# A change to a kernel

A Trainium2 kernel in raw Bass. Each change is traced through the code before it is run; then its result is given, and at the end why.

## The inputs

From the reference program:

~~~python
kernel_name = 'mk_adj_resnorm_d2_adj_r2_b460ab'
_drawn_inputs = setup_inputs
def setup_inputs(seed: int=0):
    np.random.seed(seed)
    _w = jnp.asarray
    def _rec_inputs():
        import jax
        import jax.numpy as jnp
        _gk = jax.random.key(seed)
        x = -0.0002928 + 1 * jax.random.normal(jax.random.fold_in(_gk, 1), (8, 1024, 128), jnp.float32)
        _a = jax.random.bernoulli(jax.random.fold_in(_gk, 2), 0.00195312, (8, 1024, 1024))
        _a = jnp.logical_or(_a, jnp.swapaxes(_a, -1, -2))
        _a = jnp.logical_or(_a, jnp.eye(1024, dtype=bool))
        _af = _a.astype(jnp.float32)
        _af = _af * jax.random.uniform(jax.random.fold_in(_gk, 3), (8, 1024, 1024), jnp.float32, 0.05, 1)
        adj = _af
        return (x, adj)
    x, adj = _rec_inputs()
    def _L0_gnn_setup():
        import jax, jax.numpy as jnp
        import numpy as np
        EPS = 1e-05
        N_LAYERS_TOTAL = 4
        key = jax.random.key(seed)
        ks = jax.random.split(key, 6)
        B, N, C = (16, 1024, 128)
        x = jax.random.normal(ks[0], (B, N, C), dtype=jnp.float32)
        adj = jax.random.uniform(ks[1], (B, N, N), dtype=jnp.float32)
        W = jax.random.normal(ks[2], (N_LAYERS_TOTAL, C, C), dtype=jnp.float32) * (1.0 / np.sqrt(C))
        b = jnp.zeros((N_LAYERS_TOTAL, C), dtype=jnp.float32)
        gamma = jnp.ones((N_LAYERS_TOTAL, C), dtype=jnp.float32)
        beta = jnp.zeros((N_LAYERS_TOTAL, C), dtype=jnp.float32)
        return {'x': x, 'adj': adj, 'W': W, 'b': b, 'gamma': gamma, 'beta': beta}
    _L0_gnn_all = _L0_gnn_setup()
    _L0_gnn_in = {k: v for k, v in _L0_gnn_all.items() if k in ('W', 'b', 'gamma', 'beta')}
    del _L0_gnn_all
    def _L1_gnn_setup():
        import jax, jax.numpy as jnp
        import numpy as np
        B, T, IN_CH, OUT_CH = (4, 256, 128, 128)
        NEG_INF = -1e+22
        key = jax.random.key(seed)
        kx, ka, kq, kk, kp = jax.random.split(key, 5)
        x = jax.random.normal(kx, (B, T, IN_CH), dtype=jnp.float32)
        adj = jax.random.normal(ka, (B, T, T), dtype=jnp.float32)
        s_qk = float(np.sqrt(6.0 / (IN_CH + OUT_CH)))
        WQ = jax.random.uniform(kq, (IN_CH, OUT_CH), jnp.float32, -s_qk, s_qk)
        WK = jax.random.uniform(kk, (IN_CH, OUT_CH), jnp.float32, -s_qk, s_qk)
        s_p = float(np.sqrt(6.0 / (OUT_CH + 1)))
        p = jax.random.uniform(kp, (OUT_CH,), jnp.float32, -s_p, s_p)
        return {'x': x, 'adj': adj, 'WQ': WQ, 'WK': WK, 'p': p}
    _L1_gnn_all = _L1_gnn_setup()
    _L1_gnn_in = {k: v for k, v in _L1_gnn_all.items() if k in ('WQ', 'WK', 'p')}
    del _L1_gnn_all
    return {'x': x, 'adj': adj, 'L0_gnn_W': _L0_gnn_in['W'], 'L0_gnn_b': _L0_gnn_in['b'], 'L0_gnn_gamma': _L0_gnn_in['gamma'], 'L0_gnn_beta': _L0_gnn_in['beta'], 'L1_gnn_WQ': _L1_gnn_in['WQ'], 'L1_gnn_WK': _L1_gnn_in['WK'], 'L1_gnn_p': _L1_gnn_in['p']}
def setup_inputs(seed=0):
    import zlib
    import numpy as np
    out = dict(_drawn_inputs(seed))
    spreads = {'L0_gnn_b': (0.0, 0.1), 'L0_gnn_gamma': (1.0, 0.2), 'L0_gnn_beta': (0.0, 0.1)}
    factors = {}
    for name, (base, spread) in spreads.items():
        noise = np.random.default_rng([zlib.crc32(name.encode()), seed]).standard_normal(out[name].shape)
        drawn = base * np.exp(spread * noise) if base else spread * noise
        out[name] = jnp.asarray(drawn.astype(out[name].dtype))
    for name, factor in factors.items():
        out[name] = (out[name] * factor).astype(out[name].dtype)
    return out
~~~

## The kernel

This version passes the check below. Parts that the changes do not touch are left out, as marked.

~~~python
from contextlib import ExitStack
import numpy as np
import concourse.bass as bass
from concourse import mybir
from concourse.alu_op_type import AluOpType as ALU
ACT = mybir.ActivationFunctionType
AX = mybir.AxisListType
f32, f16, i32 = mybir.dt.float32, mybir.dt.float16, mybir.dt.int32
ds = bass.ds
P = 128
B, N, C = 8, 1024, 128
LAYERS = 4
MT = N // P
NODES = B * N
TILES = NODES // P
HALF = N // 2
QH = MT // 2
CHUNKS = 2 * B
RES = 3
STREAM = B - RES
UNIT = MT * HALF
SUB = UNIT // 2
HEAD = 8
AHEAD = 4
RING = 4
GROUPS = TILES // RING
QUAD = 4
K = 24
ROUNDS = K // 8
BLOCKS = (0, 4, 6, 8, 12, 16, 20, K)
EPS = 1e-5
NEG = -1e22
TABLE_STEPS = 15
LIST, OWN, CNT, SELF, ROW = 3 * C, 3 * C + K, 3 * C + K + 1, 3 * C + K + 2, 3 * C + K + 4
INFO = ROW - LIST
def hold(eng, sem, value, passed):
    eng.wait_ge(sem, value)
    eng.sem_inc(passed, 1)
def load_values(nc, eng, words, least, most):
    _, values = nc.values_load_multi_w_load_instructions(words, engines=[eng.engine], min_val=least, max_val=most)
    return values
def later_tile(L, b, h):
    return 3 * B + CHUNKS * (L - 1) + 2 * b + h
def part_one(nc, ctx, io, mem):
    sem = lambda name: ctx.enter_context(nc.semaphore(name))
    bank = mem["bank"]
    tp, hwp, acc = bank[0:4], bank[4:6], bank[6:8]
    A, hT, hst, hws, xs, nat = mem["A"], mem["hT"], mem["hst"], mem["hws"], mem["xs"], mem["nat"]
    ring = [mem["A"][:, (2 * RES + h) * UNIT:(2 * RES + h + 1) * UNIT] for h in range(2)]
    x3 = io["x"].rearrange("b (t p) c -> b p t c", p=P)
    adj4 = io["adj"].rearrange("b (t p) m -> b t p m", p=P)
    adjT = io["adjT"]
    const_ready = sem("const_ready")
    numbers_ready = sem("numbers_ready")
    made = sem("made")
    w_in = sem("w_in")
    par_in = sem("par_in")
    x_in = [sem(f"x_in{q}") for q in range(2)]
    x_used = sem("x_used")
    nat_in = [sem(f"nat_in{k}") for k in range(QH)]
    again_in = [sem(f"again_in{h}") for h in range(2)]
    ax_ready = sem("ax_ready")
    axw_full = sem("axw_full")
    hst_ready = sem("hst_ready")
    hw_full = sem("hw_full")
    hws_ready = sem("hws_ready")
    tp_full = sem("tp_full")
    tp_free = sem("tp_free")
    acc_full = sem("acc_full")
    r_ready = sem("r_ready")
    store_done = [sem(f"store_done{h}") for h in range(2)]
    ring_in = [sem(f"ring_in{i}") for i in range(4)]
    ring_used = sem("ring_used")
    stats = sem("stats")
    norm = sem("norm")
    var_ready = sem("var_ready")
    std_ready = sem("std_ready")
    mask_done = sem("mask_done")
    key_ready = sem("key_ready")
    ext = sem("ext")
    sp_on, pool_on, dve_on = sem("sp_on"), sem("pool_on"), sem("dve_on")
    ext_done = sem("ext_done")
    const_act = sem("const_act")
    diag_in = sem("diag_in")
    rank = sem("rank")
    cls_ready = sem("cls_ready")
# ... lines 87 to 97 stand in the diff
            for h in range(2):
                for k in range(QH):
                    if not (first and h == 0):
                        hold(sp, tp_full, 8 * (2 * b + h - 1) + 2 * k + 2, sp_on)
                        if k == 0 or (k == 1 and h == 1):
                            hold(sp, key_ready, 3 * b + h + k, sp_on)
                    sp.dma_start(nat[k][:, :], adj4[ds(b, 1), h * QH + k].rearrange("o p m -> (o p) m")).then_inc(nat_in[k], 16)
                    if first and h + k == 0:
                        sp.dma_start(mem["W"][:, :].rearrange("p (l c) -> p l c", l=LAYERS), io["W"].rearrange("l i c -> i l c")).then_inc(w_in, 16)
                if first and h == 0:
                    for name, col in (("b", 0), ("gamma", 1), ("beta", 2)):
                        with nc.allow_non_contiguous_dma(reason="the small vectors, once"):
                            sp.dma_start(mem["vec"][:, col * LAYERS:(col + 1) * LAYERS], io[name].rearrange("l c -> c l")).then_inc(par_in, 16)
        loads(0, True)
        with nc.allow_non_contiguous_dma(reason="the diagonal, once"):
            for b in range(B):
                sp.dma_start(mem["diag"][:, b * MT:(b + 1) * MT], diagonal(io["adj"], b)).then_inc(diag_in, 16)
        with sp.Fori(1, B) as b:
# ... lines 116 to 144 stand in the diff
        pool.wait_ge(const_ready, 1)
        pool.affine_select(out=mem["ident"][:, :], in_=mem["ident"][:, :], compare_op=ALU.not_equal, fill=1.0,
                           base=0, pattern=[[-1, P]], channel_multiplier=1).then_inc(const_ready, 1)
        whole = hT[:, (B - 1) * N:B * N].bitcast(i32)
        pool.iota(whole, pattern=[[1, N]], base=1, channel_multiplier=0).then_inc(const_ready, 1)
        pool.memset(mem["others"][:, :], 1.0).then_inc(const_ready, 1)
        pool.wait_ge(const_ready, 4)
        pool.affine_select(out=mem["others"][:, :], in_=mem["others"][:, :], compare_op=ALU.not_equal, fill=0.0,
                           base=0, pattern=[[-1, P]], channel_multiplier=1).then_inc(const_ready, 1)
        pool.wait_ge(const_ready, 5)
        pool.wait_ge(numbers_ready, 1)
        def make_key(e, slot, buffer, tile, used):
            if used is not None:
                hold(pool, ext_done, used, pool_on)
            key = mem["key"][buffer]
            pool.tensor_scalar(key[:, :], nat[slot][:, :], 0.0, None, ALU.is_gt).then_inc(mask_done, 1)
            pool.wait_ge(mask_done, 2 * e + 1)
            pool.tensor_tensor(key[:, :], key[:, :], mem["iota"][:, :], ALU.mult).then_inc(mask_done, 1)
            pool.wait_ge(mask_done, 2 * e + 2)
            own = key[:, ds(tile * P, P)]
            pool.tensor_tensor(own, own, mem["others"][:, :], ALU.mult).then_inc(key_ready, 1)
        def layer0(b, first):
            for i, (h, slot) in enumerate(((0, 0), (0, 1), (1, 0))):
                hold(pool, nat_in[slot], 16 * (2 * b + h + 1), pool_on)
                make_key(3 * b + i, slot, i, h * QH + slot, None if first else 3 * b + i - 2)
        layer0(0, True)
        with pool.Fori(1, B) as b:
            layer0(b, False)
        pool.wait_ge(tp_full, 8 * CHUNKS)
        tables(pool, mem, made)
        def fetch(L, b, h, rest=False):
            src = adj4[ds(2 * b + h, 1), QH + 1:QH + 2] if rest else adj4[ds(b, 1), ds(h * QH + L + 1, 1)]
            pool.dma_start(nat[h], src.rearrange("o u p m -> (o u p) m")).then_inc(again_in[h], 16)
        def keys(L, b, h, rest=False):
            hold(pool, again_in[h], 16 * (B * (L - 1) + b + 1), pool_on)
            e = later_tile(L, b, h)
            make_key(e, h, h, QH + 1 if rest else h * QH + L + 1, e - 1)
            pool.wait_ge(key_ready, e + 1)
        pool.wait_ge(key_ready, 3 * B)
        for h in range(2):
            fetch(1, 0, h)
        for L in (1, 2):
            with pool.Fori(0, B - 1) as b:
                for h in range(2):
                    keys(L, b, h)
                    fetch(L, b + 1, h)
            for h in range(2):
                keys(L, B - 1, h)
                fetch(L + 1, 0, h, rest=L == 2)
        with pool.Fori(0, B // 2 - 1) as b:
            for h in range(2):
                keys(3, b, h, rest=True)
                fetch(3, b + 1, h, rest=True)
        for h in range(2):
            keys(3, B // 2 - 1, h, rest=True)
    @block.tensor
    def _(pe):
        def h_times_w(L, b, Wl):
            for q in range(2):
                pe.wait_ge(hst_ready, 2 * (B * (L - 1) + b) + q + 1)
                for t in range(QH):
                    m = q * QH + t
                    last = nc.tensor.matmul(hwp[q][:, t * C:(t + 1) * C], hst[:, m * P:(m + 1) * P], Wl, start=True, stop=True)
                last.then_inc(hw_full, 1)
        def chunk(L, b, h, unit, ring_round=None):
            pe.wait_ge(r_ready, CHUNKS * L + 2 * b + h - 1)
            for q in range(2):
                if h == 0:
                    pe.wait_ge(hws_ready, 2 * (B * (L - 1) + b) + q + 1)
                if ring_round is not None:
                    pe.wait_ge(ring_in[2 * h + q], 16 * ring_round)
                for t in range(QH):
                    m = q * QH + t
                    last = nc.tensor.matmul(acc[h][:, :], hws[:, m * C:(m + 1) * C], unit(m), start=(m == 0), stop=(m == MT - 1))
                if q == 0 and ring_round is not None:
                    last.then_inc(ring_used, 1)
            last.then_inc(acc_full, 1)
        def adj_times_x(b, h, unit, first):
            if not first:
                pe.wait_ge(ax_ready, 2 * b + h - 1)
            for q in range(2):
                if h == 0:
                    pe.wait_ge(x_in[q], 16 * (b + 1))
                pe.wait_ge(tp_free, 8 * (2 * b + h) + 7 + q)
                for t in range(QH):
                    m = q * QH + t
                    last = nc.tensor.matmul(acc[h][:, :], xs[:, m * C:(m + 1) * C], unit(h, m), start=(m == 0), stop=(m == MT - 1))
                if q == 0 and h == 1:
                    last.then_inc(x_used, 1)
            last.then_inc(acc_full, 1)
        def times_w(b, h, first=False):
            pe.wait_ge(ax_ready, 2 * b + h + 1)
            if not first:
                pe.wait_ge(r_ready, 2 * b + h - 1)
            nc.tensor.matmul(hwp[h][:, :], mem["W"][:, 0:C], hst[:, h * HALF:(h + 1) * HALF], start=True, stop=True).then_inc(axw_full, 1)
        def adj_transposed(b, h, k, first=False):
            pe.wait_ge(nat_in[k], 16 * (2 * b + h + 1))
            for q in range(2):
                if not first:
                    pe.wait_ge(tp_free, 8 * (2 * b + h) + 2 * k + q - 3)
                for t in range(QH):
                    m = q * QH + t
                    last = nc.tensor.transpose(tp[(2 * k + q) % 4][:, t * P:(t + 1) * P], nat[k][:, m * P:(m + 1) * P], mem["ident"][:, :])
                last.then_inc(tp_full, 1)
        def layer0(b, unit, first=False, last=False):
            for h in range(2):
                for k in range(1, QH):
                    adj_transposed(b, h, k, first and h == 0 and k < 2)
                    if k == 1 and h == 1:
                        times_w(b, 0, first)
                    elif k == 1 and not first:
                        times_w(b - 1, 1, isinstance(b, int) and b == 1)
                if h == 0:
                    adj_transposed(b, 1, 0)
# ... lines 259 to 299 stand in the diff
    @block.scalar
    def _(act):
        def hw_out(L, b):
            for q in range(2):
                act.wait_ge(hw_full, 2 * (B * (L - 1) + b) + q + 1)
                nc.scalar.activation(hws[:, q * HALF:(q + 1) * HALF], hwp[q][:, :], ACT.Copy).then_inc(hws_ready, 1)
        def relu(L, b, h):
            act.wait_ge(acc_full, CHUNKS * L + 2 * b + h + 1)
            nc.scalar.activation(hT[:, ds(b * N + h * HALF, HALF)], acc[h][:, :], ACT.Relu,
                                 bias=mem["bcol"][:, 0:1]).then_inc(r_ready, 1)
        def load_x(b, q):
            act.dma_start(xs[:, q * HALF:(q + 1) * HALF].rearrange("p (t c) -> p t c", t=QH),
                          x3[ds(b, 1), :, q * QH:(q + 1) * QH].rearrange("o p t c -> p (o t) c")).then_inc(x_in[q], 16)
        def ax_out(b, h):
            act.wait_ge(acc_full, 2 * b + h + 1)
            nc.scalar.activation(hst[:, h * HALF:(h + 1) * HALF], acc[h][:, :], ACT.Copy).then_inc(ax_ready, 1)
        def relu0(b, h):
            act.wait_ge(axw_full, 2 * b + h + 1)
            nc.scalar.activation(hT[:, ds(b * N + h * HALF, HALF)], hwp[h][:, :], ACT.Relu,
                                 bias=mem["bcol"][:, 0:1]).then_inc(r_ready, 1)
        def adj_out(b, h, k, unit_at):
            for q in range(2):
# ... lines 322 to 328 stand in the diff
                    if k == 1 and h == 1:
                        if first:
                            act.wait_ge(par_in, 48)
                            bias_of(0)
# ... lines 333 to 357 stand in the diff
            nc.scalar.activation(mem["bcol"][:, 0:1], mem["vec"][:, ds(L, 1)], ACT.Copy).then_inc(const_act, 1)
            act.wait_ge(const_act, L + 1)
# ... lines 360 to 373 stand in the diff
            nc.scalar.activation(mem["bn"][:, 3:4], mem["bn"][:, 2:3], ACT.Sqrt).then_inc(std_ready, 1)
        root(0)
        with act.Fori(1, LAYERS) as L:
            bias_of(L)
            with act.Fori(0, B) as b:
                hw_out(L, b)
                for h in range(2):
                    relu(L, b, h)
            root(L)
    @block.vector
    def _(dve):
        dve.wait_ge(const_ready, 3)
        nc.vector.tensor_copy(mem["iota"][:, :], hT[:, (B - 1) * N:B * N].bitcast(i32)).then_inc(numbers_ready, 1)
        dve.wait_ge(par_in, 48)
        def extract(e, buffer, tile):
            key, top = mem["key"][buffer], mem["top"][buffer]
            dve.sem_clear(ext)
            hold(dve, key_ready, e + 1, dve_on)
            for r in range(ROUNDS):
                nc.vector.max(top[:, 8 * r:8 * r + 8], key[:, :]).then_inc(ext, 1)
                dve.wait_ge(ext, 2 * r + 1)
                if r < ROUNDS - 1:
                    nc.vector.match_replace(key[:, :], top[:, 8 * r:8 * r + 8], key[:, :], 0.0).then_inc(ext, 1)
                    dve.wait_ge(ext, 2 * r + 2)
            nc.vector.tensor_copy(mem["keys"][:, ds(tile * K, K)], top[:, :]).then_inc(ext_done, 1)
        def lists_beside(L, b, h):
            if isinstance(L, int) and L == 0:
                for i, tile in ((0, 0), (1, 1)) if h == 0 else ((2, QH),):
                    extract(3 * b + i, i, MT * b + tile)
            elif isinstance(L, int) and L == LAYERS - 1:
                if b < B // 2:
                    extract(later_tile(L, b, h), h, MT * (2 * b + h) + QH + 1)
            else:
                extract(later_tile(L, b, h), h, QH * (2 * b + h) + L + 1)
        def chunk_stats(L, b, h):
            dve.wait_ge(r_ready, CHUNKS * L + 2 * b + h + 1)
            nc.vector.bn_stats(mem["st"][:, ds((2 * b + h) * 6, 6)], hT[:, ds(b * N + h * HALF, HALF)]).then_inc(stats, 1)
        def norm_steps(L):
            bn, base = mem["bn"], NORM_STEPS * L
            hold(dve, stats, CHUNKS * (L + 1), dve_on)
            nc.vector.bn_aggr(bn[:, 0:2], mem["st"][:, :]).then_inc(norm, 1)
            dve.wait_ge(norm, base + 1)
            nc.vector.tensor_scalar(bn[:, 2:3], bn[:, 1:2], EPS, None, ALU.add).then_inc(var_ready, 1)
            dve.wait_ge(std_ready, L + 1)
            nc.vector.reciprocal(bn[:, 4:5], bn[:, 3:4]).then_inc(norm, 1)
            dve.wait_ge(norm, base + 2)
            nc.vector.tensor_tensor(bn[:, 5:6], bn[:, 4:5], mem["vec"][:, ds(LAYERS + L, 1)], ALU.mult).then_inc(norm, 1)
            dve.wait_ge(norm, base + 3)
            nc.vector.tensor_tensor(bn[:, 6:7], bn[:, 0:1], bn[:, 5:6], ALU.mult).then_inc(norm, 1)
            dve.wait_ge(norm, base + 4)
            nc.vector.tensor_tensor(bn[:, 7:8], mem["vec"][:, ds(2 * LAYERS + L, 1)], bn[:, 6:7], ALU.subtract).then_inc(norm, 2)
            dve.wait_ge(norm, base + 6)
        def affine(L, b):
            for q in range(2):
                if not (isinstance(L, int) and L == 1 and isinstance(b, int) and b == 0):
                    dve.wait_ge(hw_full, 2 * (B * (L - 1) + b) - 2 + q + 1)
                nc.vector.tensor_scalar(hst[:, q * HALF:(q + 1) * HALF], hT[:, ds(b * N + q * HALF, HALF)],
                                        mem["bn"][:, 5:6], mem["bn"][:, 7:8], ALU.mult, ALU.add).then_inc(hst_ready, 1)
        def graph(L, b, last):
            for h in range(2):
                if L != 0 and h == 1 and not last:
                    affine(L, b + 1)
                if not (last and h == 1):
                    lists_beside(L, b, h)
                chunk_stats(L, b, h)
        def turn(L):
            norm_steps(L)
            affine(L + 1, 0)
            lists_beside(L, B - 1, 1)
        with dve.Fori(0, B - 1) as b:
            graph(0, b, False)
        graph(0, B - 1, True)
        turn(0)
        for L in (1, 2):
            with dve.Fori(0, B - 1) as b:
                graph(L, b, False)
            graph(L, B - 1, True)
            turn(L)
        ranking = rank_nodes(nc, dve, mem, tp[0], rank, made, ext_done, diag_in, cls_ready, cls_full)
        for b in range(B):
# ... lines 454 to 468 left out
    S = E[:, INFO * TILES:(INFO + K) * TILES]
# ... lines 470 to 554 left out
def part_two(nc, ctx, io, mem):
# ... lines 556 to 559 left out
    A = mem["A"]
    at = [0]
    def carve(cols):
        a = at[0]
        at[0] += cols
        return A[:, a:a + cols]
# ... lines 566 to 598 left out
    def rows_free(eng, b):
        if b >= AHEAD:
            eng.wait_ge(tab_out[b % AHEAD], 16 * (b // AHEAD))
            eng.wait_ge(placed[b % AHEAD], 16 * MT * (b // AHEAD))
# ... lines 603 to 638 left out
    def _(dve):
        info = mem["E"][:, 0:INFO * TILES]
        def lists_into_rows(b):
            u = b % AHEAD
            nc.vector.tensor_copy(row3[u][:, :, LIST:ROW], info[:, ds(b * INFO * MT, INFO * MT)].rearrange("p (t w) -> p t w", w=INFO)).then_inc(info_set, 1)
            nc.vector.tensor_copy(rank_of[u].bitcast(i32), mem["ranki"][:, ds(b * MT, MT)]).then_inc(info_set, 1)
        def affine(b):
            for q in range(2):
                nc.vector.tensor_scalar(hst[:, q * HALF:(q + 1) * HALF], hT[:, ds(b * N + q * HALF, HALF)],
                                        bn[:, 5:6], bn[:, 7:8], ALU.mult, ALU.add).then_inc(h_ready, 1)
        def graph(b):
# ... lines 650 to 652 left out
            for q in range(2):
                dve.wait_ge(hrow_full, 2 * b + q + 1)
                nc.vector.tensor_tensor(z[u][:, q * HALF:(q + 1) * HALF], hp[q][:, :], z[u][:, q * HALF:(q + 1) * HALF], ALU.add).then_inc(zst, 1)
# ... lines 656 to 719 left out
    def _(act):
# ... lines 721 to 723 left out
        def x1T_out(b):
            for q in range(2):
                act.wait_ge(x1T_full, 2 * b + q + 1)
                nc.scalar.activation(x1T[:, q * HALF:(q + 1) * HALF], xp[q][:, :], ACT.Copy,
                                     accum_out=xsum[:, ds(2 * b + q, 1)]).then_inc(x1T_ready, 1)
# ... lines 729 to 742 left out
def part_three(nc, ctx, io, mem):
    sem = lambda name: ctx.enter_context(nc.semaphore(name))
    A = mem["A"]
    at = [0]
    def carve(cols):
        a = at[0]
        at[0] += cols
        return A[:, a:a + cols]
    R = range(RING)
# ... lines 752 to 764 left out
    assert at[0] <= 2 * (RES + 1) * UNIT
# ... lines 766 to 786 left out
    def slots_of(eng, g):
        return load_values(nc, eng, plan[:, ds(g, 1), 0:RING], 1, K)
    def for_slots(eng, n, body):
        body(0)
        for s in range(1, 4):
            with eng.If(n > s):
                body(s)
        with eng.If(n > 4):
            body(4)
            for s in range(5, 8):
                with eng.If(n > s):
                    body(s)
            with eng.If(n > 8):
                body(8)
                for s in range(9, K):
                    with eng.If(n > s):
                        body(s)
                eng.nop()
            eng.nop()
    @block.sync
    def _(sp):
        full = sp.value_load(mem["full"][0:1, 0:1], min_val=0, max_val=NODES)
        with sp.If(full < 1):
            sp.dma_start(minus_p, io["p"].rearrange("(o c) -> o c", o=1).to_broadcast([P, C])).then_inc(p_in, 16)
            def load(i, v, first):
# ... lines 812 to 818 left out
                sp.dma_start(mine[v], io["sorted"][ds(at * P, P), :]).then_inc(mine_in[v], 16)
            for v in range(2 * RING):
                load(0, v, True)
            with sp.Fori(1, GROUPS // 2) as i:
# ... lines 823 to 825 left out
    def _(pool):
        full = pool.value_load(mem["full"][0:1, 0:1], min_val=0, max_val=NODES)
        with pool.If(full < 1):
# ... lines 829 to 843 left out
            def group(i, half, scatters):
                n = slots_of(pool, 2 * i + half)
                for r in R:
                    gathers(i, half, r, n[r], isinstance(i, int) and i + half == 0)
# ... lines 848 to 852 left out
            with pool.Fori(1, GROUPS // 2) as i:
# ... lines 854 to 862 left out
    def _(act):
        full = act.value_load(mem["full"][0:1, 0:1], min_val=0, max_val=NODES)
        with act.If(full < 1):
# ... lines 866 to 890 left out
            with act.Fori(1, GROUPS // 2) as i:
# ... lines 892 to 895 left out
    def _(pe):
        full = pe.value_load(mem["full"][0:1, 0:1], min_val=0, max_val=NODES)
        with pe.If(full < 1):
# ... lines 899 to 908 left out
            with pe.Fori(0, GROUPS // 2) as i:
# ... lines 910 to 914 left out
    def _(dve):
        full = dve.value_load(mem["full"][0:1, 0:1], min_val=0, max_val=NODES)
        with dve.If(full < 1):
# ... lines 918 to 922 left out
            for r in range(0, RING, 2):
                nc.vector.tensor_scalar(G[r][:, ds(n[r] * 2 * C, (QUAD - 1) * 2 * C)], mem["ones"][:, 0:1].to_broadcast([P, (QUAD - 1) * 2 * C]), 0.0, None, ALU.mult).then_inc(fin, 1)
# ... lines 925 to 987 left out
            def group(g, half, stage):
                v = load_values(nc, dve, plan[:, ds(g, 1), :], 1, 16 * K * GROUPS)
# ... lines 990 to 1000 left out
            with dve.Fori(1, GROUPS // 2) as i:
# ... lines 1002 to 1007 left out
def part_four(nc, ctx, io, mem):
    sem = lambda name: ctx.enter_context(nc.semaphore(name))
    A, bank = mem["A"], mem["bank"]
    at = [0]
    def carve(cols):
        a = at[0]
        at[0] += cols
        return A[:, a:a + cols]
# ... lines 1016 to 1046 left out
    def _(sp):
        full = sp.value_load(mem["full"][0:1, 0:1], min_val=0, max_val=NODES)
        with sp.If(full > 0):
# ... lines 1050 to 1052 left out
            def graph(b, first):
                if not first:
                    sp.wait_ge(d_o, MT * b)
                for dst, c in ((qrow, 0), (xrow, C)):
                    sp.dma_start(dst.rearrange("p (t c) -> p t c", c=C), qx[ds(b, 1), :, :, c:c + C].rearrange("o p t c -> p (o t) c")).then_inc(d_in, 16)
                def load(t):
                    sp.dma_start(adj, adj4[ds(b, 1), ds(t, 1)].rearrange("o u p m -> (o u p) m")).then_inc(d_adj, 16)
                def store(t):
                    sp.wait_ge(d_o, MT * b + t + 1)
                    sp.dma_start(io["out"][ds(b * N + t * P, P), :], o).then_inc(d_out, 16)
                load(0)
                with sp.Fori(0, MT - 1) as t:
# ... lines 1065 to 1068 left out
            with sp.Fori(1, B) as b:
# ... lines 1070 to 1072 left out
    def _(pe):
        full = pe.value_load(mem["full"][0:1, 0:1], min_val=0, max_val=NODES)
        with pe.If(full > 0):
            with pe.Fori(0, B) as b:
                pe.wait_ge(d_in, 32 * b + 64)
                for i in range(6):
                    if i >= 2:
                        pe.wait_ge(d_colT, 6 * b + i - 1)
                    if i >= 4:
                        last = nc.tensor.matmul(tb[i % 2][:, :], wk, xT[:, (i - 4) * HALF:(i - 3) * HALF], start=True, stop=True)
# ... lines 1083 to 1087 left out
                with pe.Fori(0, MT) as t:
                    tile = MT * b + t
                    with pe.Fori(0, P // 2) as i:
                        for u in range(2):
                            pe.wait_ge(d_h, P * tile + 2 * i + u + 1)
                            for j in range(MT):
                                last = nc.tensor.matmul(sb_[j // QH][:, ds(2 * i + u + (j % QH) * P, 1)], H[u][:, j * P:(j + 1) * P], pcol, start=True, stop=True)
# ... lines 1095 to 1111 left out
    def _(act):
        full = act.value_load(mem["full"][0:1, 0:1], min_val=0, max_val=NODES)
        with act.If(full > 0):
            with act.Fori(0, B) as b:
                for i in range(6):
                    act.wait_ge(d_rowT, 6 * b + i + 1)
                    nc.scalar.activation((qT, xT, kT)[i // 2][:, (i % 2) * HALF:(i % 2 + 1) * HALF], tb[i % 2][:, :], ACT.Copy).then_inc(d_colT, 1)
                with act.Fori(0, MT) as t:
                    tile = MT * b + t
                    act.wait_ge(d_s, P * (tile + 1))
                    for q in range(2):
                        nc.scalar.activation(scT[:, q * HALF:(q + 1) * HALF], sb_[q][:, :], ACT.Copy).then_inc(d_sT, 1)
                    act.wait_ge(d_mx, tile + 1)
                    nc.scalar.activation(att, masked, ACT.Exp, bias=nmax, accum_out=den).then_inc(d_e, 1)
                    for q in range(2):
                        act.wait_ge(d_eT, 2 * tile + q + 1)
                        nc.scalar.activation(attT[:, q * HALF:(q + 1) * HALF], ab[q][:, :], ACT.Copy).then_inc(d_w, 1)
# ... lines 1129 to 1131 left out
    def _(dve):
        full = dve.value_load(mem["full"][0:1, 0:1], min_val=0, max_val=NODES)
        with dve.If(full > 0):
            def node(tile, t, i, u, first):
# ... lines 1136 to 1138 left out
                nc.vector.tensor_copy(kcol[u], kT[:, ds(t * P + 2 * i + u, 1)]).then_inc(d_k, 1)
                dve.wait_ge(d_k, n + 1)
                nc.vector.tensor_scalar(H[u], qT, kcol[u], 0.0, ALU.add, ALU.max).then_inc(d_h, 1)
            def tile_of(b, t, first_out):
# ... lines 1143 to 1149 left out
                for q in range(2):
                    half = slice(q * HALF, (q + 1) * HALF)
# ... lines 1152 to 1157 left out
                step(nc.vector.scalar_tensor_tensor(y, yb[:, 0:C], rden, xrow[:, ds(t * C, C)], ALU.mult, ALU.add), 6)
# ... lines 1159 to 1166 left out
            def whole(b, t, first):
                if first:
                    for u in range(2):
                        node(0, 0, 0, u, True)
                    with dve.Fori(1, P // 2) as i:
                        for u in range(2):
                            node(0, 0, i, u, False)
                else:
                    with dve.Fori(0, P // 2) as i:
# ... lines 1176 to 1180 left out
            with dve.Fori(1, MT) as t:
                whole(0, t, False)
            with dve.Fori(1, B) as b:
                hold(dve, d_colT, 6 * b + 6, dve_on4)
                with dve.Fori(0, MT) as t:
                    whole(b, t, False)
def program(nc, io):
    ctx = ExitStack()
    with ctx:
        sb = lambda name, cols, dt=f32: ctx.enter_context(nc.sbuf_tensor(name, [P, cols], dt))
        mem = {
            "bank": [ctx.enter_context(nc.psum_tensor(f"bank{i}", [P, HALF], f32)) for i in range(8)],
            "A": sb("A", (2 * RES + 2) * UNIT), "hT": sb("hT", NODES), "hst": sb("hst", N), "hws": sb("hws", N),
            "E": sb("E", (QH + 1) * N), "W": sb("W", LAYERS * C),
            "vec": sb("vec", 3 * LAYERS), "ident": sb("ident", P), "iota": sb("iota", N, f16),
            "key": [sb(f"key{k}", N, f16) for k in range(3)], "top": [sb(f"top{k}", K, f16) for k in range(3)],
            "keys": sb("keys", TILES * K, f16), "bcol": sb("bcol", 1), "st": sb("st", 6 * CHUNKS), "bn": sb("bn", 8),
# ... lines 1198 to 1208 left out
_NAMES = (("x", "x"), ("adj", "adj"), ("W", "L0_gnn_W"), ("b", "L0_gnn_b"), ("gamma", "L0_gnn_gamma"), ("beta", "L0_gnn_beta"),
          ("WQ", "L1_gnn_WQ"), ("WK", "L1_gnn_WK"), ("p", "L1_gnn_p"))
def kernel(**inputs):
# ... lines 1212 to 1215 left out
    for short, name in _NAMES:
        a = np.ascontiguousarray(inputs[name])
        arrays[f"in_{short}"] = a
        io[short] = nc.dram_tensor(f"in_{short}", a.shape, mybir.dt.from_np(a.dtype), kind="ExternalInput").ap()
    io["adjT"] = nc.dram_tensor("adj_transposed", [STREAM, 2, P, UNIT], f32, kind="Internal").ap()
    io["qx"] = nc.dram_tensor("rows_qx", [NODES + B, 2 * C], f32, kind="Internal").ap()
    io["sorted"] = nc.dram_tensor("rows_sorted", [NODES, ROW], f32, kind="Internal").ap()
    io["out"] = nc.dram_tensor("out", [NODES, C], f32, kind="ExternalOutput").ap()
# ... lines 1224 to 1226 left out
~~~

## The check

Each version is built for the chip and then run in the instruction-level simulator with its race detector on. The run must end, and the outputs must be finite and agree with the reference within bounds. A version can fail by a data race, a semaphore race, a deadlock, NaN or inf, wrong values, a read of memory that it has not written, or a refusal by the build. The simulator fills memory that was never written with NaN and refuses most reads of bytes that still belong to an earlier tile.

## Change 1, to the kernel above

~~~diff
--- before.py
+++ after.py
@@ -87,11 +87,6 @@
     cls_full = sem("cls_full")
     NORM_STEPS = 6
     block = ctx.enter_context(nc.Block())
-    def each_graph(eng, resident, streamed):
-        with eng.Fori(0, RES) as b:
-            resident(b)
-        with eng.Fori(RES, B) as b:
-            streamed(b)
     @block.sync
     def _(sp):
         def loads(b, first):
@@ -116,29 +111,26 @@
             loads(b, False)
         sp.wait_ge(acc_full, CHUNKS)
         for h in range(2):
-            sp.wait_ge(store_done[h], 32 * STREAM)
-        def stream(L, b, first):
+            sp.wait_ge(store_done[h], 16 * STREAM)
+        def stream(L, s, before):
             for h in range(2):
                 for q in range(2):
-                    if first and q == 0:
-                        if not isinstance(L, int):
-                            sp.wait_ge(ring_used, 2 * STREAM * (L - 1) - 1 + h)
-                    elif q == 0:
-                        sp.wait_ge(ring_used, 2 * STREAM * (L - 1) + 2 * (b - RES) + h - 1)
-                    elif first:
-                        if not isinstance(L, int):
-                            sp.wait_ge(acc_full, CHUNKS * L - 1 + h)
-                    else:
-                        sp.wait_ge(acc_full, CHUNKS * L + 2 * (b - 1) + h + 1)
+                    if not (isinstance(s, int) and isinstance(L, int)):
+                        if q == 0:
+                            sp.wait_ge(ring_used, 2 * STREAM * (L - 1) + 2 * s + h - 1)
+                        else:
+                            sp.wait_ge(acc_full, CHUNKS * L + 2 * before + h + 1)
                     sp.dma_start(ring[h][:, q * SUB:(q + 1) * SUB],
-                                 adjT[ds(b - RES, 1), h, :, q * SUB:(q + 1) * SUB].rearrange("o p e -> (o p) e")).then_inc(ring_in[2 * h + q], 16)
-        stream(1, RES, True)
-        with sp.Fori(RES + 1, B) as b:
-            stream(1, b, False)
+                                 adjT[ds(s, 1), h, :, q * SUB:(q + 1) * SUB].rearrange("o p e -> (o p) e")).then_inc(ring_in[2 * h + q], 16)
+        def layer(L):
+            stream(L, 0, -1)
+            with sp.Fori(1, RES + 1) as s:
+                stream(L, s, 2 * s - 1)
+            with sp.Fori(RES + 1, STREAM) as s:
+                stream(L, s, RES + s - 1)
+        layer(1)
         with sp.Fori(2, LAYERS) as L:
-            stream(L, RES, True)
-            with sp.Fori(RES + 1, B) as b:
-                stream(L, b, False)
+            layer(L)
     @block.gpsimd
     def _(pool):
         pool.memset(mem["ident"][:, :], 0.0).then_inc(const_ready, 1)
@@ -259,41 +251,38 @@
                 elif not last:
                     adj_transposed(b + 1, 0, 0)
                 adj_times_x(b, h, unit, first)
-        def resident(b):
-            return lambda h, m: A[:, ds((2 * b + h) * UNIT + m * HALF, HALF)]
+        def resident(i):
+            return lambda h, m: A[:, ds((2 * i + h) * UNIT + m * HALF, HALF)]
         def in_ring(h, m):
             return ring[h][:, m * HALF:(m + 1) * HALF]
         pe.wait_ge(const_ready, 2)
         adj_transposed(0, 0, 0, True)
         pe.wait_ge(w_in, 16)
         layer0(0, resident(0), first=True)
-        layer0(1, resident(1))
-        with pe.Fori(2, RES) as b:
-            layer0(b, resident(b))
-        with pe.Fori(RES, B - 1) as b:
+        layer0(1, in_ring)
+        with pe.Fori(1, RES) as i:
+            layer0(2 * i, resident(i))
+            layer0(2 * i + 1, in_ring)
+        with pe.Fori(2 * RES, B - 1) as b:
             layer0(b, in_ring)
         layer0(B - 1, in_ring, last=True)
         times_w(B - 1, 1)
         def later_layer(L):
-            with pe.Fori(0, RES) as b:
+            def streamed(b, s):
                 h_times_w(L, b, mem["W"][:, ds(L * C, C)])
                 for h in range(2):
-                    chunk(L, b, h, lambda m: resident(b)(h, m))
-            def streamed(b):
-                h_times_w(L, b, mem["W"][:, ds(L * C, C)])
+                    chunk(L, b, h, lambda m: in_ring(h, m), ring_round=STREAM * (L - 1) + s + 1)
+            with pe.Fori(0, RES) as i:
+                h_times_w(L, 2 * i, mem["W"][:, ds(L * C, C)])
                 for h in range(2):
-                    chunk(L, b, h, lambda m: in_ring(h, m), ring_round=STREAM * (L - 1) + b - RES + 1)
+                    chunk(L, 2 * i, h, lambda m: resident(i)(h, m))
+                streamed(2 * i + 1, i)
             if isinstance(L, int):
-                with pe.Fori(RES, B - 2) as b:
-                    streamed(b)
                 pe.wait_ge(cls_ready, 1)
                 nc.tensor.matmul(tp[0][:, 0:K], mem["below"][:, :], mem["of_class"][:, :], start=True, stop=True)
                 nc.tensor.matmul(tp[0][:, K:2 * K], mem["ones"][:, :], mem["of_class"][:, :], start=True, stop=True).then_inc(cls_full, 1)
-                with pe.Fori(B - 2, B) as b:
-                    streamed(b)
-            else:
-                with pe.Fori(RES, B) as b:
-                    streamed(b)
+            with pe.Fori(2 * RES, B) as b:
+                streamed(b, b - RES)
         with pe.Fori(1, LAYERS - 1) as L:
             later_layer(L)
         later_layer(LAYERS - 1)
@@ -322,7 +311,7 @@
                 act.wait_ge(tp_full, 8 * (2 * b + h) + 2 * k + q + 1)
                 dst = unit_at(h, q).rearrange("p (m n) -> p m n", n=HALF)[:, :, k * P:(k + 1) * P]
                 nc.scalar.activation(dst, tp[(2 * k + q) % 4][:, :].rearrange("p (m n) -> p m n", n=P), ACT.Copy).then_inc(tp_free, 1)
-        def layer0(b, unit_at, next_at, first=False, streamed=False, store_waits=0):
+        def layer0(b, unit_at, next_at, s=None, next_s=None, first=False):
             for h in range(2):
                 for k in range(1, QH):
                     adj_out(b, h, k, unit_at)
@@ -333,25 +322,24 @@
                         relu0(b, 0)
                     elif k == 1 and not first:
                         relu0(b - 1, 1)
-                if streamed:
+                if s is not None:
                     act.wait_ge(tp_free, 8 * (2 * b + h) + 8)
-                    for q in range(2):
-                        act.dma_start(adjT[ds(b - RES, 1), h, :, q * SUB:(q + 1) * SUB].rearrange("o p e -> (o p) e"), ring[h][:, q * SUB:(q + 1) * SUB]).then_inc(store_done[h], 16)
+                    act.dma_start(adjT[ds(s, 1), h].rearrange("o p e -> (o p) e"), ring[h][:, :]).then_inc(store_done[h], 16)
                 if h == 0:
-                    if store_waits == 2:
-                        act.wait_ge(store_done[1], 32 * (b - RES))
+                    if not (s is None or isinstance(s, int) and s == 0):
+                        act.wait_ge(store_done[1], 16 * s)
                     adj_out(b, 1, 0, unit_at)
                 elif next_at is not None:
-                    if store_waits > 0:
-                        act.wait_ge(store_done[0], 32 * (b + 1 - RES))
+                    if not (next_s is None or isinstance(next_s, int) and next_s == 0):
+                        act.wait_ge(store_done[0], 16 * next_s)
                     adj_out(b + 1, 0, 0, next_at)
                     act.wait_ge(x_used, b + 1)
                     load_x(b + 1, 0)
                 ax_out(b, h)
                 if h == 1 and next_at is not None:
                     load_x(b + 1, 1)
-        def resident(b):
-            return lambda h, q: A[:, ds((2 * b + h) * UNIT + q * SUB, SUB)]
+        def resident(i):
+            return lambda h, q: A[:, ds((2 * i + h) * UNIT + q * SUB, SUB)]
         def in_ring(h, q):
             return ring[h][:, q * SUB:(q + 1) * SUB]
         def bias_of(L):
@@ -360,14 +348,16 @@
         for q in range(2):
             load_x(0, q)
         adj_out(0, 0, 0, resident(0))
-        layer0(0, resident(0), resident(1), first=True)
-        with act.Fori(1, RES - 1) as b:
-            layer0(b, resident(b), resident(b + 1))
-        layer0(RES - 1, resident(RES - 1), in_ring)
-        layer0(RES, in_ring, in_ring, streamed=True, store_waits=1)
-        with act.Fori(RES + 1, B - 1) as b:
-            layer0(b, in_ring, in_ring, streamed=True, store_waits=2)
-        layer0(B - 1, in_ring, None, streamed=True, store_waits=2)
+        layer0(0, resident(0), in_ring, next_s=0, first=True)
+        layer0(1, in_ring, resident(1), s=0)
+        with act.Fori(1, RES - 1) as i:
+            layer0(2 * i, resident(i), in_ring, next_s=i)
+            layer0(2 * i + 1, in_ring, resident(i + 1), s=i)
+        layer0(2 * RES - 2, resident(RES - 1), in_ring, next_s=RES - 1)
+        layer0(2 * RES - 1, in_ring, in_ring, s=RES - 1, next_s=RES)
+        with act.Fori(2 * RES, B - 1) as b:
+            layer0(b, in_ring, in_ring, s=b - RES, next_s=b + 1 - RES)
+        layer0(B - 1, in_ring, None, s=STREAM - 1)
         relu0(B - 1, 1)
         def root(L):
             act.wait_ge(var_ready, L + 1)
~~~

### Trace

1. Hunks in order.
 - Helper `each_graph` is removed.
 - SP: the final store waits go from `32 * STREAM` to `16 * STREAM`. `stream(L, s, before)` is indexed by stream slot s, and `layer(L)` runs s=0, 1..3, 4. It touches `ring`, `adjT`, `ring_in`, `ring_used` and `acc_full`.
 - PE: graphs 0, 2, 4 become resident in pairs of A units. Graphs 1, 3, 5, 6, 7 use the ring, in layer 0 and later.
 - ACT: `layer0` takes `s` and `next_s`. One store DMA per half replaces two, and the `store_done` waits are 16 per store.
 - ACT: `resident(i)` is re-indexed, and the sequence of layer0 calls is rewritten.

2. Does the removed helper have users? No printed line calls `each_graph`. Lines 454 to 468 are left out, so their content stays unknown. The printed old PE, SP and ACT code wrote its loops directly.

3. Graph to slot mapping. B=8, RES=3, STREAM=5.
 - PE layer 0: `layer0(0, resident(0))`, `layer0(1, in_ring)`. `Fori(1, RES)` gives i=1 (graphs 2, 3) and i=2 (graphs 4, 5). `Fori(2 * RES, B - 1)` gives b=6, then graph 7. All eight occur once, in order.
 - ACT: 0 resident(0), 1 ring s=0. The loop `Fori(1, RES - 1)` has the single trip i=1: graph 2 at resident(1), graph 3 in the ring with s=1 and next resident(2). Then 4 is resident(2), 5 is ring s=2, next_s=3. Loop b=6 has s=3, next_s=4. Graph 7 has s=4.
 - The `adj_out(b + 1, 0, 0, next_at)` destinations agree: after 0 the ring, after 1 resident(1), after 2 the ring, after 3 resident(2), after 4 the ring, after 5, 6 the ring. PE reads the same places.
 - Resident units are 2i+h, at most 5. The ring is units 6 and 7, so nothing overlaps.

4. Can ACT overwrite ring data that PE still reads? For `ring[0]` of graph 3, the first write is in layer0(2), h=1. ACT has earlier executed `ax_out(1, 0)`, which waits `acc_full` 3, after PE's matmuls on graph 1, half 0. For `ring[1]` of graph 3, the write in layer0(3), h=0 follows `ax_out(1, 1)` (acc_full 4). For consecutive ring graphs 5, 6: `ring[0]` of 6 is written after `ax_out(5, 0)`, and `ring[1]` of 6 after `ax_out(5, 1)`. Those waits order every reuse.

5. Can ACT overwrite ring data that a store still reads? A store is now one DMA: `.then_inc(store_done[h], 16)`.
 - `ring[0]`: before graph 1 there is no wait, with no store issued. Before graph 3, next_s=1 waits 16, meaning store 0. Before 5, next_s=2 waits 32. Before 6, next_s=3 waits 48, and store s=2 of half 0 was issued in the h=0 trip of layer0(5). Before 7 the wait is 64, stores 0..3.
 - `ring[1]`: graph 3 waits 16, 5 waits 32, 6 waits 48, 7 waits 64, each before `adj_out(b, 1, 0)`.
 - Each wait equals everything issued on that semaphore so far, so two stores never share it in flight. The Trainium skill's DMA page warns that partial increments of two such DMAs can meet one wait; that does not arise here.

6. Does the store read finished data? `act.wait_ge(tp_free, 8 * (2 * b + h) + 8)` precedes it. Each half makes 4 × 2 = 8 `tp_free` increments. At graph 1, h=0 the value is 24: graph 0's 16 plus 8, and `adj_out(1, 1, 0)` comes later in the program. All 4096 columns of `ring[0]` are therefore written. At h=1 the value is 32, likewise exact.
 Shape: `adjT[ds(s, 1), h]` is [1, 128, 4096], rearranged to [128, 4096], and `ring[h][:, :]` is [128, 4096]. Each row is 16 KiB contiguous over 128 partitions, far from the descriptor limit. The issuer is ACT, which is a legal plain DMA issuer.

7. SP's start: `acc_full` 16 means all layer-0 ring reads by PE are done. `store_done[h]` at `16 * STREAM` = 80 matches five stores per half. The DRAM read and the ring overwrite are both ordered.

8. SP waits, layer 1. s=0 has integer L and s, so no wait; step 7 covers it. For s=1, h=0, q=0: `ring_used` 0+2+0-1 = 1, graph 1's first chunk. q=1: `acc_full` 16+2·1+0+1 = 19. PE's numbering for graph 1, h=0 in layer 1 is 16+2+1 = 19. s=2: before=3, h=1 gives 16+6+2 = 24, which is graph 3, h=1. s=3: before=5. s=4: RES+4-1 = 6, the graph of slot 3. The map 1, 3, 5, 6 is exact.

9. Layer turn. L=2, s=0, before=-1: `acc_full` is 32-2+h+1 = 31+h, graph 7 of layer 1. `ring_used` is 10+h-1 = 9+h, the ninth and tenth increments, slot 4. L=3 gives 47+h and 19+h. The old first-trip expressions `CHUNKS * L - 1 + h` are the same numbers.

10. PE side: `ring_round=STREAM * (L - 1) + s + 1`. For L=1: graph 1 gives 1, 3 gives 2, 5 gives 3, 6 gives 4, 7 gives 5. For L=2, graph 1 gives 6. SP issues one load per ring_in semaphore per slot, so 16 times these values match. A load's successor is issued only after PE consumed that sub-unit, so `ring_in` has one DMA in flight.

11. Deadlock? SP loads slot s+1 half h after PE finishes slot s half h. PE needs slot s+1 only after a resident graph or immediately. Nothing PE waits for in slot s depends on a later load. For L=3 the class matmuls come after graph 5, as before (the old loop ended at B-2=6), so the order against `cls_ready` and `tp[0]` does not move.

12. Other uses of b. `times_w(b - 1, 1, isinstance(b, int) and b == 1)` still sees the integer 1 for graph 1. With i=1, b=2·i uses the r_ready wait 2·1+1-1 = 2, from relu0(0,0) and relu0(0,1). On ACT, relu0(1, 1) is issued in layer0(2). Before it, the PE wait for `times_w(1,1)` is satisfied, since ACT already did relu0 for graphs 0,0 and 0,1. `x_used` and `load_x(b + 1, 0)` follow b only. Python closures take `i`, and `ds((2 * i + h) * UNIT + ...)` keeps the affine form of the old index.

13. Later uses of A: parts two to four carve it afresh, and no printed line depends on which graph was resident. DVE and Pool index by b alone.

14. Weighing: no printed place gives a fault. The riskiest new access is the ACT write into `ring[0]` for graph 3 while store 0 may be reading it. It is closed by `act.wait_ge(store_done[0], 16 * next_s)` with next_s=1. Next is SP's reload of slot 1, closed by `before` = 2s-1. The forecast is that the version passes, with small doubt over the omitted lines.

Verdict before the run: it passes the check (chance of passing: 92 in 100).

### Result

The version failed with a data race.

~~~text
RaceCondition: Single-core race (core 0)
WRITE(A) without proper synchronization with prior op WRITE(A) that updates ring_in0 to 64, but this WRITE only waited on ring_in0 >= 48. Both are SDMA packets (numbered per (queue, engine) ring, over the whole run, in the order their producers registered them): prior is packets on HWDGE queue of SP (qSPDynamicHW) engines 0,1,2,3,4,5,6,7,8,9,10,11,12,13,14,15 (#88 on engine 0); current is packets on HWDGE queue of SP (qSPDynamicHW) engines 0,1,2,3,4,5,6,7,8,9,10,11,12,13,14,15 (#92 on engine 0): same ring (engine 0), but no packet from #88 up to (not including) #92 carries DMB or WB, and a bit [cut]
Prior Instruction I-204 :  SP DMACopy out=[dt.float32@A_set+24576:[[32768, 128], [1, 2048]], R64[SP_bcreg0_lo:SP_bcreg0_hi]] in=[dt.float32@adj_transposed_set:R[SP_tmp_202][[4096, 128], [1, 2048]], R64[SP_bcreg0_lo:SP_bcreg0_hi]] queue=qSPDynamicHW mode=Copy oob_is_err=True cce_op=AluOpType.bypass single_packet=False ant_dge_precooked=True  update:S[ring_in0]+=16
Current Instruction I-236 :  SP DMACopy out=[dt.float32@A_set+24576:[[32768, 128], [1, 2048]]] in=[dt.float32@adj_transposed_set+4194304:[[4096, 128], [1, 2048]]] queue=qSPDynamicHW mode=Copy oob_is_err=True cce_op=AluOpType.bypass single_packet=False ant_dge_precooked=True  update:S[ring_in0]+=16
~~~

## Trying a fix

Prior I-204 is the looped `ring[0]`, q=0 load of slot 3, raising `ring_in0` from 48 to 64. Current I-236 reads `adj_transposed_set+4194304`, 4 times 1048576 elements: slot 4, with no register offset. So `sp.Fori(RES + 1, STREAM)`, range 4 to 5, hands its one trip a plain integer. In `layer(1)` both L and s are then integers, and the change's `if not (isinstance(s, int) and isinstance(L, int))` drops all four waits. SP last waited at slot 3: `ring_used` 5, behind slot 2's load, hence 48. The message's end is cut. Slot 4 needs `ring_used` 7 and 8 and `acc_full` 29 and 30. Only slot 0 may go without, so the condition must also test `s == 0`. ACT's similar tests already do.

~~~diff
--- before.py
+++ after.py
@@ -116,5 +116,5 @@
             for h in range(2):
                 for q in range(2):
-                    if not (isinstance(s, int) and isinstance(L, int)):
+                    if not (isinstance(s, int) and s == 0 and isinstance(L, int)):
                         if q == 0:
                             sp.wait_ge(ring_used, 2 * STREAM * (L - 1) + 2 * s + h - 1)
~~~

Slot 4 of layer 1 now waits for `ring_used` 7, which PE raises for graph 6 after its wait for `ring_in0` 64; q=1 and h=1 are covered alike by `acc_full` 29, `ring_used` 8 and `acc_full` 30. PE reaches these counts without slot 4, so no cycle arises. Slot 0 is unchanged. Other one-trip loops test for 0 or 1 explicitly. A fault hidden in later layers is the remaining risk, and a small one. Chance of passing: 94 in 100.

The patched version passed the check.

The pass confirms that restoring the slot 4 waits of layer 1 closes the race; the patched version was not run on a chip. The patch cures the fault and adds no more order than the ring needs: slot 0 of layer 1 still goes without waits, and nothing of the change is given up. One statement needs correcting: "SP last waited at slot 3: `ring_used` 5" names only the first wait of slot 3. It is followed by `acc_full` 27, `ring_used` 6 and `acc_full` 28. All four belong to graph 5, whose loads are those of slot 2, so 48 stands.

## Why change 1 failed

For these ring loads a wait may be left out only where an earlier wait already covers the reuse. Here that is slot 0 of layer 1, after `sp.wait_ge(acc_full, CHUNKS)` and the `store_done` waits. Before the change the explicit `first` argument, False inside the loop, kept these waits whatever the type of the index.

The hazard is real on a chip too. The Trainium skill's DMA page says that two DMAs through one engine are not ordered. Slot 4 can also overwrite graph 6's units before PE reads them, and its increments share `ring_in` with slot 3.

The trace in hindsight. Step 8 went wrong. "s=4: RES+4-1 = 6, the graph of slot 3. The map 1, 3, 5, 6 is exact" computes a wait value without asking whether the wait is emitted. It assumed that a `Fori` index is never a Python integer.

The printed code hinted otherwise. `times_w(b - 1, 1, isinstance(b, int) and b == 1)` tests type and value together, whereas SP's new guard tests type alone. The loop's bounds, 4 and 5, stood in the diff.

Step 10's "A load's successor is issued only after PE consumed that sub-unit, so `ring_in` has one DMA in flight" is false for slot 4 in layer 1. Step 11's "SP loads slot s+1 half h after PE finishes slot s half h" is false there as well. So is step 14's "no printed place gives a fault": its closure by `before` = 2s-1 holds for slots 1 to 3 and says nothing of slot 4. The layer-turn values in step 9 recount correctly.

To carry over. When a wait is skipped by `isinstance(index, int)` instead of an explicit flag, check every loop with a single trip, because its index may be a plain integer; establish that each wait is emitted before computing its value.
